# Rebalancing the CIN kernel across engines: layer-0 products formed in place on GpSimd, more whole-fp32 slots, re-sized rings and merged weight setup

A Trainium2 kernel in raw Bass, reviewed for correctness before it was run.

## The reference

~~~python
import numpy as np
import jax
import jax.numpy as jnp
def _softmax(x, axis=-1):
    return jax.nn.softmax(x, axis=axis)
def _gelu(x):
    return jax.nn.gelu(x, approximate=True)
def _silu(x):
    return jax.nn.silu(x)
def _sigmoid(x):
    return jax.nn.sigmoid(x)
def _layernorm(x, axis=-1, eps=1e-05):
    m = jnp.mean(x, axis=axis, keepdims=True)
    v = jnp.var(x, axis=axis, keepdims=True)
    return (x - m) / jnp.sqrt(v + eps)
def _scatter_add(tgt, idx, src, axis=0):
    return tgt.at[idx].add(src)
def _segment_sum(src, seg, n):
    return jax.ops.segment_sum(src, seg, n)
kernel_name = 'mk_rec_standalone_d1_rec_r8_48d5c0'
def setup_inputs(seed: int=0):
    np.random.seed(seed)
    _w = jnp.asarray
    def _rec_inputs():
        import jax
        import jax.numpy as jnp
        _rk = jax.random.key(seed)
        r_cin_inputs = 7.22013e-05 + 1.00017 * jax.random.normal(jax.random.fold_in(_rk, 1), (512, 32, 64), jnp.float32)
        return r_cin_inputs
    r_cin_inputs = _rec_inputs()
    def _L0_rec_setup():
        import jax, jax.numpy as jnp
        import numpy as np
        FIELD = 32
        DIM = 64
        LAYER_SIZE = (128, 128)
        def _cin(x, weights, biases):
            B, F, D = x.shape
            hidden = x
            finals = []
            n_layers = len(weights)
            for i, (w, b) in enumerate(zip(weights, biases)):
                size = w.shape[0]
                z = jnp.einsum('bhd,bfd->bhfd', hidden, x).reshape(B, hidden.shape[1] * F, D)
                y = jnp.einsum('bcd,oc->bod', z, w) + b[None, :, None]
                y = jax.nn.relu(y)
                if i != n_layers - 1:
                    hidden, direct = (y[:, :size // 2, :], y[:, size // 2:, :])
                else:
                    direct = y
                finals.append(direct)
            return jnp.concatenate(finals, axis=1).sum(-1)
        key = jax.random.key(seed)
        ks = jax.random.split(key, 5)
        B = 512
        x = jax.random.normal(ks[0], (B, FIELD, DIM), dtype=jnp.float32)
        field_nums = [FIELD]
        params = {}
        for i, size in enumerate(LAYER_SIZE):
            in_ch = field_nums[-1] * field_nums[0]
            fan = 1.0 / np.sqrt(in_ch)
            params[f'w{i}'] = jax.random.uniform(ks[1 + 2 * i % 4], (size, in_ch), minval=-fan, maxval=fan, dtype=jnp.float32)
            params[f'b{i}'] = jax.random.uniform(ks[2 + 2 * i % 4], (size,), minval=-fan, maxval=fan, dtype=jnp.float32)
            field_nums.append(size // 2)
        return {'cin_inputs': x, 'w0': params['w0'], 'b0': params['b0'], 'w1': params['w1'], 'b1': params['b1']}
    _L0_rec_all = _L0_rec_setup()
    _L0_rec_in = {k: v for k, v in _L0_rec_all.items() if k in ('w0', 'b0', 'w1', 'b1')}
    del _L0_rec_all
    return {'r_cin_inputs': r_cin_inputs, 'L0_rec_w0': _L0_rec_in['w0'], 'L0_rec_b0': _L0_rec_in['b0'], 'L0_rec_w1': _L0_rec_in['w1'], 'L0_rec_b1': _L0_rec_in['b1']}
def reference(r_cin_inputs, L0_rec_w0, L0_rec_b0, L0_rec_w1, L0_rec_b1):
    import jax
    import jax.numpy as jnp
    def _L0_rec_ref(cin_inputs, w0, b0, w1, b1):
        import jax, jax.numpy as jnp
        import numpy as np
        FIELD = 32
        DIM = 64
        LAYER_SIZE = (128, 128)
        def _cin(x, weights, biases):
            B, F, D = x.shape
            hidden = x
            finals = []
            n_layers = len(weights)
            for i, (w, b) in enumerate(zip(weights, biases)):
                size = w.shape[0]
                z = jnp.einsum('bhd,bfd->bhfd', hidden, x).reshape(B, hidden.shape[1] * F, D)
                y = jnp.einsum('bcd,oc->bod', z, w) + b[None, :, None]
                y = jax.nn.relu(y)
                if i != n_layers - 1:
                    hidden, direct = (y[:, :size // 2, :], y[:, size // 2:, :])
                else:
                    direct = y
                finals.append(direct)
            return jnp.concatenate(finals, axis=1).sum(-1)
        return _cin(cin_inputs, [w0, w1], [b0, b1])
    y = _L0_rec_ref(r_cin_inputs, L0_rec_w0, L0_rec_b0, L0_rec_w1, L0_rec_b1)
    return y
_drawn_inputs = setup_inputs
def setup_inputs(seed=0):
    import zlib
    import numpy as np
    out = dict(_drawn_inputs(seed))
    spreads = {}
    factors = {}
    for name, (base, spread) in spreads.items():
        noise = np.random.default_rng([zlib.crc32(name.encode()), seed]).standard_normal(out[name].shape)
        drawn = base * np.exp(spread * noise) if base else spread * noise
        out[name] = jnp.asarray(drawn.astype(out[name].dtype))
    for name, factor in factors.items():
        out[name] = (out[name] * factor).astype(out[name].dtype)
    return out
~~~

## The kernel before

This version passed the check below.

~~~python
from contextlib import ExitStack
import concourse.bass as bass
from concourse import mybir
F32 = mybir.dt.float32
F32R = mybir.dt.float32r
ALU = mybir.AluOpType
ACT = mybir.ActivationFunctionType
AX_X = mybir.AxisListType.X
P = 128
F = 32
HID = 64
C = 1024
BANK = 512
KK = P // F
SLOTS = 10
L0_SLOTS = (0, 2)
L1_SLOTS = tuple(r for r in range(SLOTS) if r not in L0_SLOTS)
NATIVE = (5, 9)
LOW_DVE = (7,)
Z_RING, HL_RING, XB_RING = 5, 4, 2
LEAD = 4
REST_SLOT, XSPLIT_SLOT, RELU1_SLOT, SUM1_SLOT, RELU0_SLOT, SUM0_SLOT = 2, 3, 4, 5, 7, 8
def cin_kernel(nc: bass.Bass, x_rows, w0_fwd, w0_bwd, w1_tiles, b0, b1, out):
    N = x_rows.shape[1]
    D = 64
    NB = N // C
    SB = C // D
    LAST = NB - 1
    NC = C // BANK
    def exists(b, r):
        return 0 <= b <= LAST if r in L1_SLOTS else -1 <= b < LAST
    order = [(b, r) for b in range(-1, NB) for r in range(SLOTS) if exists(b, r)]
    kinds = {
        "all": lambda r: True,
        "cross": lambda r: r in L1_SLOTS,
        "split": lambda r: r not in NATIVE,
        "low_dve": lambda r: r not in NATIVE and r in LOW_DVE,
        "low_pool": lambda r: r not in NATIVE and r not in LOW_DVE,
    }
    per_block = {k: sum(f(r) for r in range(SLOTS)) for k, f in kinds.items()}
    upto = {k: {} for k in kinds}
    for k, f in kinds.items():
        n = 0
        for b, r in order:
            n += f(r)
            upto[k][b, r] = n
    units_of = {k: [u for u in order if f(u[1])] for k, f in kinds.items()}
    assert 2 * per_block["all"] % Z_RING == 0 and 2 * per_block["split"] % HL_RING == 0
    ctx = ExitStack()
    with ctx:
        def sb(name, shape, dt=F32):
            return ctx.enter_context(nc.sbuf_tensor(name, shape, dt))
        def sem(name):
            return ctx.enter_context(nc.semaphore(name))
        w1n = sb("w1n", [P, 2 * len(NATIVE), P])
        w1h = sb("w1h", [P, 16, P], F32R)
        w1l = sb("w1l", [P, 16, P], F32R)
        w0h = sb("w0h", [P, 4, P], F32R)
        w0l = sb("w0l", [P, 4, P], F32R)
        wr = sb("wr", [P, P], F32R)
        pick = sb("pick", [P, 8, P], F32R)
        bias0 = sb("bias0", [P, 1])
        bias1 = sb("bias1", [P, 1])
        x4 = sb("x4", [P, 2, C])
        rot = sb("rot", [P, 2, 2, C])
        rot16 = sb("rot16", [P, C])
        xs = sb("xs", [P, 2, C], F32R)
        z = sb("z", [P, Z_RING, 2, C])
        zh = sb("zh", [P, HL_RING, 2, C], F32R)
        zl = sb("zl", [P, HL_RING, 2, C], F32R)
        zr = sb("zr", [P, C])
        zrs = sb("zrs", [P, C], F32R)
        y0r = sb("y0r", [P, C])
        y1r = sb("y1r", [P, C])
        hid4 = sb("hid4", [P, 2, 2, C])
        sums0 = sb("sums0", [P, N // D])
        sums1 = sb("sums1", [P, N // D])
        y0 = ctx.enter_context(nc.psum_tensor("y0", [P, C], F32))
        y1 = ctx.enter_context(nc.psum_tensor("y1", [P, C], F32))
        xb = ctx.enter_context(nc.psum_tensor("xb", [P, XB_RING, C], F32))
        w0a = z[:, 0, 0, 0:512].rearrange("p (j o) -> p j o", j=4)
        w0b = z[:, 0, 0, 512:1024].rearrange("p (j o) -> p j o", j=4)
        w0s = z[:, 0, 1, 0:512].rearrange("p (j o) -> p j o", j=4)
        ra, rb, rs = z[:, 1, 0, 0:128], z[:, 1, 0, 128:256], z[:, 1, 0, 256:384]
        picks = z[:, 2, 0, :]
        w1 = z[:, 3].rearrange("p a (t o) -> p (a t) o", o=P)
        rl = sb("rl", [P, P], F32R)
        s_w0_in, s_wr_in, s_w1_in, s_b_in = sem("s_w0_in"), sem("s_wr_in"), sem("s_w1_in"), sem("s_b_in")
        s_w0_zero, s_wr_zero = sem("s_w0_zero"), sem("s_wr_zero")
        s_w0_sum, s_w0_high, s_w0_low = sem("s_w0_sum"), sem("s_w0_high"), sem("s_w0_low")
        s_wr_sum, s_wr_high, s_wr_low, s_wr_put = sem("s_wr_sum"), sem("s_wr_high"), sem("s_wr_low"), sem("s_wr_put")
        s_w1_high, s_w1_low = sem("s_w1_high"), sem("s_w1_low")
        s_pick0, s_pick1, s_pick = sem("s_pick0"), sem("s_pick1"), sem("s_pick")
        s_x4_in = [sem("s_x4_in0"), sem("s_x4_in1")]
        s_rot_in = [sem("s_rot_in0"), sem("s_rot_in1")]
        s_rot16_in = sem("s_rot16_in")
        s_hid_in = [sem("s_hid_in0"), sem("s_hid_in1")]
        s_xhigh, s_xsplit = sem("s_xhigh"), sem("s_xsplit")
        s_xb = sem("s_xb")
        s_mult = sem("s_mult")
        s_high = sem("s_high")
        s_low_dve, s_low_pool = sem("s_low_dve"), sem("s_low_pool")
        s_used = sem("s_used")
        s_rest_mult, s_rest_high, s_rest_low, s_rest_used = (
            sem("s_rest_mult"), sem("s_rest_high"), sem("s_rest_low"), sem("s_rest_used"))
        s_relu0, s_relu1, s_sum0, s_sum1 = sem("s_relu0"), sem("s_relu1"), sem("s_sum0"), sem("s_sum1")
        s_out = sem("s_out")
        def blocks(eng, iteration):
            for b in (-1, 0, 1):
                iteration(b, 0)
            with eng.Fori(0, (NB - 4) // 2) as pair:
                iteration(2, pair * 2)
                iteration(3, pair * 2)
            for b in (LAST - 1, LAST):
                iteration(b, 0)
        def count(kind, u, past):
            return upto[kind][u] + per_block[kind] * past
        def wait_unit(eng, s, kind, u, past):
            eng.wait_ge(s, count(kind, u, past))
        def back(kind, u, n):
            i = upto[kind][u] - 1 - n
            return units_of[kind][i] if i >= 0 else None
        def slot_of(kind, u, ring):
            return (upto[kind][u] - 1) % ring
        def wait_low(eng, u, past):
            if u[1] in LOW_DVE:
                wait_unit(eng, s_low_dve, "low_dve", u, past)
            else:
                wait_unit(eng, s_low_pool, "low_pool", u, past)
        block = ctx.enter_context(nc.Block())
        @block.sync
        def _(sp):
            def load(n, past):
                cols = bass.ds(n * C + C * past, C)
                if n >= 1:
                    sp.wait_ge(s_rest_mult, n + past)
                for g in range(KK):
                    sp.dma_start(rot16[g * F:(g + 1) * F, :], x_rows[16:16 + F, cols]).then_inc(s_rot16_in, 16)
                for q in range(2):
                    for g in range(KK):
                        rows = bass.AP(x_rows.tensor, x_rows.offset + g * N, [[N, F], [KK * N, 4], [1, N]])
                        sp.dma_start(rot[g * F:(g + 1) * F, q, :, :],
                                     rows[:, 2 * q:2 * q + 2, cols]).then_inc(s_rot_in[q], 16)
                if n >= 2:
                    sp.wait_ge(s_xsplit, n - 1 + past)
                for g in range(KK):
                    sp.dma_start(x4[g * F:(g + 1) * F, n % 2, :], x_rows[0:F, cols]).then_inc(s_x4_in[n % 2], 16)
            def copy_hidden(n, past):
                sp.wait_ge(s_relu0, n + 1 + past)
                for half in range(2):
                    for g in range(KK):
                        sp.dma_start(hid4[g * F:(g + 1) * F, n % 2, half, :],
                                     y0r[half * F:(half + 1) * F, :]).then_inc(s_hid_in[n % 2], 16)
            sp.dma_start(w0a, w0_fwd[0:512, :].rearrange("(j p) o -> p j o", p=P)).then_inc(s_w0_in, 16)
            sp.wait_ge(s_w0_zero, 1)
            sp.dma_start(w0b[:, 1:4, :], w0_bwd[128:512, :].rearrange("(j p) o -> p j o", p=P)).then_inc(s_w0_in, 16)
            sp.dma_start(w0b[F:P, 0, :], w0_bwd[F:P, :]).then_inc(s_w0_in, 16)
            load(0, 0)
            for g in range(2):
                sp.dma_start(ra[g * F:(g + 1) * F, :], w0_fwd[512:544, :]).then_inc(s_wr_in, 16)
                sp.dma_start(rb[g * F:(g + 1) * F, :], w0_bwd[512:544, :]).then_inc(s_wr_in, 16)
            sp.dma_start(bias0[:, :], b0).then_inc(s_b_in, 16)
            sp.dma_start(bias1[:, :], b1).then_inc(s_b_in, 16)
            sp.dma_start(w1, w1_tiles.rearrange("p (t o) -> p t o", o=P)).then_inc(s_w1_in, 16)
            sp.wait_ge(s_wr_high, 1)
            sp.wait_ge(s_wr_low, 1)
            for g in range(2):
                rows = slice(F * g + 16, F * g + 32)
                sp.dma_start(wr[rows, :].bitcast(F32), rl[rows, :].bitcast(F32)).then_inc(s_wr_put, 16)
            def iteration(b, past):
                if b + 2 <= LAST:
                    load(b + 2, past)
                if b + 1 <= LAST:
                    copy_hidden(b + 1, past)
            blocks(sp, iteration)
            sp.wait_ge(s_sum0, NB)
            sp.dma_start(out[0:HID, :], sums0[HID:P, :]).then_inc(s_out, 16)
            sp.wait_ge(s_sum1, NB)
            sp.dma_start(out[HID:HID + P, :], sums1[:, :]).then_inc(s_out, 16)
            sp.wait_ge(s_out, 32)
        @block.gpsimd
        def _(pool):
            nc.gpsimd.memset(picks, 0.0).then_inc(s_pick0, 1)
            pool.wait_ge(s_pick0, 1)
            for part in range(2):
                v = picks[part * F:(part + 1) * F, :].rearrange("p (t g h) -> p t g h", t=8, g=KK)
                nc.gpsimd.affine_select(out=v, in_=v, compare_op=ALU.not_equal, fill=1.0, base=0,
                                        pattern=[[-KK, 8], [-1, KK], [0, F]],
                                        channel_multiplier=1).then_inc(s_pick1, 1)
            def iteration(b, past):
                for r in range(SLOTS):
                    u = (b, r)
                    if exists(*u) and r not in NATIVE and r not in LOW_DVE:
                        wait_unit(pool, s_high, "split", u, past)
                        s = slot_of("split", u, HL_RING)
                        nc.gpsimd.tensor_tensor(zl[:, s], z[:, slot_of("all", u, Z_RING)], zh[:, s],
                                                ALU.subtract).then_inc(s_low_pool, 1)
            blocks(pool, iteration)
        @block.scalar
        def _(act):
            act.wait_ge(s_w0_sum, 1)
            nc.scalar.activation(w0h[:, :, :], w0s, ACT.Copy).then_inc(s_w0_high, 1)
            act.wait_ge(s_pick1, 2)
            nc.scalar.activation(pick[:, :, :].rearrange("p t o -> p (t o)"), picks, ACT.Copy).then_inc(s_pick, 1)
            act.wait_ge(s_wr_sum, 1)
            act.wait_ge(s_wr_zero, 1)
            nc.scalar.activation(wr[0:2 * F, :], rs[0:2 * F, :], ACT.Copy).then_inc(s_wr_high, 1)
            act.wait_ge(s_w1_in, 16)
            nc.scalar.activation(w1h[:, :, :], w1, ACT.Copy).then_inc(s_w1_high, 1)
            act.wait_ge(s_b_in, 32)
            def relu1(b, past):
                wait_unit(act, s_used, "all", (b, SLOTS - 1), past)
                if b >= 1:
                    act.wait_ge(s_sum1, b + past)
                nc.scalar.activation(y1r[:, :], y1[:, :], ACT.Relu, bias=bias1[:, :]).then_inc(s_relu1, 1)
            def iteration(b, past):
                n = b + 1
                for r in range(SLOTS):
                    u = (b, r)
                    if exists(*u) and r not in NATIVE:
                        wait_unit(act, s_mult, "all", u, past)
                        free = back("split", u, HL_RING)
                        if free:
                            wait_unit(act, s_used, "all", free, past)
                        nc.scalar.activation(zh[:, slot_of("split", u, HL_RING)], z[:, slot_of("all", u, Z_RING)],
                                             ACT.Copy).then_inc(s_high, 1)
                    if r == REST_SLOT and n <= LAST:
                        act.wait_ge(s_rest_mult, n + 1 + past)
                        if n >= 1:
                            act.wait_ge(s_rest_used, n + past)
                        nc.scalar.activation(zrs[:, :], zr[:, :], ACT.Copy).then_inc(s_rest_high, 1)
                    if r == XSPLIT_SLOT and n <= LAST:
                        act.wait_ge(s_x4_in[n % 2], 64 * (n // 2 + 1) + 32 * past)
                        if n >= 2:
                            wait_unit(act, s_xb, "cross", (n - 2, SLOTS - 1), past)
                        nc.scalar.activation(xs[:, n % 2, :], x4[:, n % 2, :], ACT.Copy).then_inc(s_xhigh, 1)
                    if r == RELU1_SLOT and b >= 1:
                        relu1(b - 1, past)
                    if r == RELU0_SLOT and n <= LAST:
                        act.wait_ge(s_rest_used, n + 1 + past)
                        if n >= 1:
                            m = n - 1
                            act.wait_ge(s_hid_in[m % 2], 128 * (m // 2 + 1) + 64 * past)
                            act.wait_ge(s_sum0, n + past)
                        nc.scalar.activation(y0r[:, :], y0[:, :], ACT.Relu, bias=bias0[:, :]).then_inc(s_relu0, 1)
            blocks(act, iteration)
            relu1(LAST, 0)
        @block.vector
        def _(dve):
            nc.vector.memset(w0b[:, 0, :], 0.0).then_inc(s_w0_zero, 1)
            nc.vector.memset(wr[:, :].bitcast(F32), 0.0).then_inc(s_wr_zero, 1)
            dve.wait_ge(s_w0_in, 48)
            nc.vector.tensor_tensor(w0s, w0a, w0b, ALU.add).then_inc(s_w0_sum, 1)
            dve.wait_ge(s_w0_high, 1)
            nc.vector.tensor_tensor(w0l[:, :, :], w0s, w0h[:, :, :], ALU.subtract).then_inc(s_w0_low, 1)
            dve.wait_ge(s_wr_in, 64)
            nc.vector.tensor_tensor(rs[0:2 * F, :], ra[0:2 * F, :], rb[0:2 * F, :], ALU.add).then_inc(s_wr_sum, 1)
            dve.wait_ge(s_wr_high, 1)
            nc.vector.tensor_tensor(rl[0:2 * F, :], rs[0:2 * F, :], wr[0:2 * F, :], ALU.subtract).then_inc(s_wr_low, 1)
            dve.wait_ge(s_w0_low, 1)
            dve.wait_ge(s_wr_low, 1)
            dve.wait_ge(s_pick, 1)
            def low(u, past):
                wait_unit(dve, s_high, "split", u, past)
                s = slot_of("split", u, HL_RING)
                nc.vector.tensor_tensor(zl[:, s], z[:, slot_of("all", u, Z_RING)], zh[:, s],
                                        ALU.subtract).then_inc(s_low_dve, 1)
            def sum1(b, past):
                dve.wait_ge(s_relu1, b + 1 + past)
                nc.vector.tensor_reduce(sums1[:, bass.ds(b * SB + SB * past, SB)],
                                        y1r[:, :].rearrange("p (s d) -> p s d", d=D), AX_X,
                                        ALU.add).then_inc(s_sum1, 1)
            def iteration(b, past):
                n = b + 1
                for r in range(SLOTS):
                    u = (b, r)
                    if exists(*u):
                        free = back("all", u, Z_RING)
                        if free and free[1] in NATIVE:
                            wait_unit(dve, s_used, "all", free, past)
                        elif free:
                            wait_low(dve, free, past)
                        zu = z[:, slot_of("all", u, Z_RING)]
                        if r in L0_SLOTS:
                            q = L0_SLOTS.index(r)
                            dve.wait_ge(s_x4_in[n % 2], 64 * (n // 2 + 1) + 32 * past)
                            dve.wait_ge(s_rot_in[q], 64 * (n + 1) + 64 * past)
                            nc.vector.tensor_tensor(zu, x4[:, n % 2, :].unsqueeze(1).broadcast_to([P, 2, C]),
                                                    rot[:, q], ALU.mult).then_inc(s_mult, 1)
                        else:
                            if r == L1_SLOTS[0]:
                                dve.wait_ge(s_hid_in[b % 2], 128 * (b // 2 + 1) + 64 * past)
                            wait_unit(dve, s_xb, "cross", u, past)
                            xbu = xb[:, slot_of("cross", u, XB_RING), :]
                            nc.vector.tensor_tensor(zu, xbu.unsqueeze(1).broadcast_to([P, 2, C]), hid4[:, b % 2],
                                                    ALU.mult).then_inc(s_mult, 1)
                    if r == REST_SLOT and n <= LAST:
                        dve.wait_ge(s_x4_in[n % 2], 64 * (n // 2 + 1) + 32 * past)
                        dve.wait_ge(s_rot16_in, 64 * (n + 1) + 64 * past)
                        if n >= 1:
                            dve.wait_ge(s_rest_low, n + past)
                        nc.vector.tensor_tensor(zr[:, :], x4[:, n % 2, :], rot16[:, :], ALU.mult).then_inc(s_rest_mult, 1)
                    if r - 1 in LOW_DVE and exists(b, r - 1):
                        low((b, r - 1), past)
                    if r == REST_SLOT + 1 and n <= LAST:
                        dve.wait_ge(s_rest_high, n + 1 + past)
                        nc.vector.tensor_tensor(zrs[F:2 * F, :], zr[F:2 * F, :], zrs[F:2 * F, :],
                                                ALU.subtract).then_inc(s_rest_low, 1)
                    if r == XSPLIT_SLOT + 1 and n <= LAST:
                        dve.wait_ge(s_xhigh, n + 1 + past)
                        nc.vector.tensor_tensor(xs[F:2 * F, n % 2, :], x4[F:2 * F, n % 2, :], xs[F:2 * F, n % 2, :],
                                                ALU.subtract).then_inc(s_xsplit, 1)
                    if r == SUM1_SLOT and b >= 1:
                        sum1(b - 1, past)
                    if r == SUM0_SLOT and n <= LAST:
                        dve.wait_ge(s_relu0, n + 1 + past)
                        nc.vector.tensor_reduce(sums0[HID:P, bass.ds(n * SB + SB * past, SB)],
                                                y0r[HID:P, :].rearrange("p (s d) -> p s d", d=D), AX_X,
                                                ALU.add).then_inc(s_sum0, 1)
                    if b == -1 and r == L0_SLOTS[1]:
                        dve.wait_ge(s_w1_high, 1)
                        for k, native in enumerate(NATIVE):
                            t = L1_SLOTS.index(native)
                            nc.vector.tensor_copy(w1n[:, 2 * k:2 * k + 2, :], w1[:, 2 * t:2 * t + 2, :]).then_inc(s_w1_low, 1)
                        nc.vector.tensor_tensor(w1l[:, :, :], w1, w1h[:, :, :],
                                                ALU.subtract).then_inc(s_w1_low, 1)
                        dve.wait_ge(s_w1_low, 1 + len(NATIVE))
            blocks(dve, iteration)
            sum1(LAST, 0)
        @block.tensor
        def _(pe):
            pe.wait_ge(s_w0_low, 1)
            pe.wait_ge(s_w0_high, 1)
            pe.wait_ge(s_pick, 1)
            def broadcast_x(u, past):
                b, r = u
                t = L1_SLOTS.index(r)
                if t == 0:
                    pe.wait_ge(s_xsplit, b + 1 + past)
                free = back("cross", u, XB_RING)
                if free:
                    wait_unit(pe, s_mult, "all", free, past)
                for c in range(NC):
                    last = nc.tensor.matmul(xb[:, slot_of("cross", u, XB_RING), c * BANK:(c + 1) * BANK],
                                            pick[:, t, :], xs[:, b % 2, c * BANK:(c + 1) * BANK],
                                            start=True, stop=True)
                last.then_inc(s_xb, 1)
            def contract(u, past):
                b, r = u
                if r in L0_SLOTS:
                    q = L0_SLOTS.index(r)
                    y, wh, wl, w, first, final = y0, w0h, w0l, None, q == 0, False
                    tiles = (2 * q, 2 * q + 1)
                    if first and b >= 0:
                        pe.wait_ge(s_relu0, b + 1 + past)
                else:
                    t = L1_SLOTS.index(r)
                    y, wh, wl, w, first, final = y1, w1h, w1l, w1n, t == 0, t == 7
                    tiles = (2 * t, 2 * t + 1)
                    if first and b >= 1:
                        pe.wait_ge(s_relu1, b + past)
                    if first and b == 0:
                        pe.wait_ge(s_w1_high, 1)
                        pe.wait_ge(s_w1_low, 1 + len(NATIVE))
                zs = slot_of("all", u, Z_RING)
                if r in NATIVE:
                    wait_unit(pe, s_mult, "all", u, past)
                    at = 2 * NATIVE.index(r)
                    terms = [(w[:, at + k, :], z[:, zs, k]) for k in range(2)]
                    groups = [terms]
                else:
                    wait_unit(pe, s_high, "split", u, past)
                    s = slot_of("split", u, HL_RING)
                    groups = [[(ww[:, tile, :], zh[:, s, k]) for k, tile in enumerate(tiles) for ww in (wh, wl)],
                              [(wh[:, tile, :], zl[:, s, k]) for k, tile in enumerate(tiles)]]
                for n_group, group in enumerate(groups):
                    if n_group == 1:
                        wait_low(pe, u, past)
                    for n_term, (weights, moving) in enumerate(group):
                        for c in range(NC):
                            last = nc.tensor.matmul(
                                y[:, c * BANK:(c + 1) * BANK], weights, moving[:, c * BANK:(c + 1) * BANK],
                                start=first and n_group == 0 and n_term == 0,
                                stop=final and n_group == len(groups) - 1 and n_term == len(group) - 1)
                last.then_inc(s_used, 1)
            def iteration(b, past):
                n = b + 1
                for r in range(SLOTS):
                    ahead = (b + (r + LEAD) // SLOTS, (r + LEAD) % SLOTS)
                    if ahead[1] in L1_SLOTS and exists(*ahead):
                        broadcast_x(ahead, past)
                    if exists(b, r):
                        contract((b, r), past)
                    if r == REST_SLOT and n <= LAST:
                        if n == 0:
                            pe.wait_ge(s_wr_put, 32)
                            pe.wait_ge(s_wr_high, 1)
                        pe.wait_ge(s_rest_low, n + 1 + past)
                        for c in range(NC):
                            last = nc.tensor.matmul(y0[:, c * BANK:(c + 1) * BANK], wr[:, :],
                                                    zrs[:, c * BANK:(c + 1) * BANK], start=False, stop=True)
                        last.then_inc(s_rest_used, 1)
            blocks(pe, iteration)
def kernel(r_cin_inputs, L0_rec_w0, L0_rec_b0, L0_rec_w1, L0_rec_b1):
    import numpy as np
    import concourse.bacc as bacc
    from concourse.bass_utils import run_bass_kernel_spmd
    x = np.asarray(r_cin_inputs)
    B, F_, D = x.shape
    x = x.transpose(1, 0, 2).reshape(F_, B * D)
    x_rows = np.ascontiguousarray(np.concatenate([x, x[:16]], axis=0))
    w0 = np.asarray(L0_rec_w0).T.reshape(F_, F_, -1)
    i = np.arange(F_)
    near = np.stack([w0[i, (i + k) % F_] for k in range(17)]).reshape(17 * F_, -1)
    far = np.stack([w0[(i + k) % F_, i] for k in range(17)]).reshape(17 * F_, -1)
    w1 = np.asarray(L0_rec_w1).T.reshape(2, 32, 8, 4, -1).transpose(3, 1, 2, 0, 4).reshape(128, -1)
    arrays = {
        "x_rows": x_rows,
        "w0_fwd": np.ascontiguousarray(near),
        "w0_bwd": np.ascontiguousarray(far),
        "w1_tiles": np.ascontiguousarray(w1),
        "b0": np.ascontiguousarray(np.asarray(L0_rec_b0).reshape(-1, 1)),
        "b1": np.ascontiguousarray(np.asarray(L0_rec_b1).reshape(-1, 1)),
    }
    nc = bacc.Bacc("TRN2", target_bir_lowering=False, num_devices=1)
    args = [nc.dram_tensor(name, a.shape, mybir.dt.from_np(a.dtype), kind="ExternalInput").ap()
            for name, a in arrays.items()]
    args.append(nc.dram_tensor("out", (192, B), F32, kind="ExternalOutput").ap())
    cin_kernel(nc, *args)
    r = run_bass_kernel_spmd(nc, [arrays], core_ids=[0])
    return np.ascontiguousarray(r.results[0]["out"].T)
~~~

## The change

The change takes load off the Vector engine by moving the layer-0 products, the 16-offset remainder product and the small high/low subtractions to GpSimd. Layer-0 products are now written in place over the `rot` buffer, so the `z` ring carries only layer-1 units and shrinks to four slots, while the high/low ring grows to five. Five layer-1 slots run as plain fp32 matmuls. Weights are stored per slot as `wh`/`wl` for split slots or `wn` for whole ones, and all of them are prepared before the main loop.

~~~diff
--- before.py
+++ after.py
@@ -12,15 +12,16 @@
 C = 1024
 BANK = 512
 KK = P // F
 SLOTS = 10
-L0_SLOTS = (0, 2)
+L0_SLOTS = (0, 1)
 L1_SLOTS = tuple(r for r in range(SLOTS) if r not in L0_SLOTS)
-NATIVE = (5, 9)
-LOW_DVE = (7,)
-Z_RING, HL_RING, XB_RING = 5, 4, 2
+NATIVE = (3, 5, 6, 8, 9)
+LOW_DVE = (2, 7)
+Z_RING, HL_RING, XB_RING = 4, 5, 2
 LEAD = 4
-REST_SLOT, XSPLIT_SLOT, RELU1_SLOT, SUM1_SLOT, RELU0_SLOT, SUM0_SLOT = 2, 3, 4, 5, 7, 8
+REST_SLOT, XSPLIT_SLOT, RELU1_SLOT, SUM1_SLOT, RELU0_SLOT, SUM0_SLOT = 1, 3, 3, 7, 7, 8
+SPLIT_SLOTS = tuple(r for r in range(SLOTS) if r not in NATIVE)
 def cin_kernel(nc: bass.Bass, x_rows, w0_fwd, w0_bwd, w1_tiles, b0, b1, out):
     N = x_rows.shape[1]
     D = 64
     NB = N // C
@@ -32,8 +33,9 @@
     order = [(b, r) for b in range(-1, NB) for r in range(SLOTS) if exists(b, r)]
     kinds = {
         "all": lambda r: True,
         "cross": lambda r: r in L1_SLOTS,
+        "square": lambda r: r in L0_SLOTS,
         "split": lambda r: r not in NATIVE,
         "low_dve": lambda r: r not in NATIVE and r in LOW_DVE,
         "low_pool": lambda r: r not in NATIVE and r not in LOW_DVE,
     }
@@ -44,20 +46,18 @@
         for b, r in order:
             n += f(r)
             upto[k][b, r] = n
     units_of = {k: [u for u in order if f(u[1])] for k, f in kinds.items()}
-    assert 2 * per_block["all"] % Z_RING == 0 and 2 * per_block["split"] % HL_RING == 0
+    assert 2 * per_block["cross"] % Z_RING == 0 and 2 * per_block["split"] % HL_RING == 0
     ctx = ExitStack()
     with ctx:
         def sb(name, shape, dt=F32):
             return ctx.enter_context(nc.sbuf_tensor(name, shape, dt))
         def sem(name):
             return ctx.enter_context(nc.semaphore(name))
-        w1n = sb("w1n", [P, 2 * len(NATIVE), P])
-        w1h = sb("w1h", [P, 16, P], F32R)
-        w1l = sb("w1l", [P, 16, P], F32R)
-        w0h = sb("w0h", [P, 4, P], F32R)
-        w0l = sb("w0l", [P, 4, P], F32R)
+        wh = sb("wh", [P, len(SPLIT_SLOTS), 2, P], F32R)
+        wl = sb("wl", [P, len(SPLIT_SLOTS), 2, P], F32R)
+        wn = sb("wn", [P, len(NATIVE), 2, P])
         wr = sb("wr", [P, P], F32R)
         pick = sb("pick", [P, 8, P], F32R)
         bias0 = sb("bias0", [P, 1])
         bias1 = sb("bias1", [P, 1])
@@ -83,22 +83,25 @@
         w0s = z[:, 0, 1, 0:512].rearrange("p (j o) -> p j o", j=4)
         ra, rb, rs = z[:, 1, 0, 0:128], z[:, 1, 0, 128:256], z[:, 1, 0, 256:384]
         picks = z[:, 2, 0, :]
         w1 = z[:, 3].rearrange("p a (t o) -> p (a t) o", o=P)
+        def raw(r):
+            if r in L0_SLOTS:
+                return w0s[:, 2 * L0_SLOTS.index(r):2 * L0_SLOTS.index(r) + 2, :]
+            return w1[:, 2 * L1_SLOTS.index(r):2 * L1_SLOTS.index(r) + 2, :]
         rl = sb("rl", [P, P], F32R)
         s_w0_in, s_wr_in, s_w1_in, s_b_in = sem("s_w0_in"), sem("s_wr_in"), sem("s_w1_in"), sem("s_b_in")
         s_w0_zero, s_wr_zero = sem("s_w0_zero"), sem("s_wr_zero")
-        s_w0_sum, s_w0_high, s_w0_low = sem("s_w0_sum"), sem("s_w0_high"), sem("s_w0_low")
+        s_w0_sum, s_w_high, s_w_low, s_w_whole = sem("s_w0_sum"), sem("s_w_high"), sem("s_w_low"), sem("s_w_whole")
         s_wr_sum, s_wr_high, s_wr_low, s_wr_put = sem("s_wr_sum"), sem("s_wr_high"), sem("s_wr_low"), sem("s_wr_put")
-        s_w1_high, s_w1_low = sem("s_w1_high"), sem("s_w1_low")
         s_pick0, s_pick1, s_pick = sem("s_pick0"), sem("s_pick1"), sem("s_pick")
         s_x4_in = [sem("s_x4_in0"), sem("s_x4_in1")]
         s_rot_in = [sem("s_rot_in0"), sem("s_rot_in1")]
         s_rot16_in = sem("s_rot16_in")
         s_hid_in = [sem("s_hid_in0"), sem("s_hid_in1")]
         s_xhigh, s_xsplit = sem("s_xhigh"), sem("s_xsplit")
         s_xb = sem("s_xb")
-        s_mult = sem("s_mult")
+        s_mult, s_square = sem("s_mult"), sem("s_square")
         s_high = sem("s_high")
         s_low_dve, s_low_pool = sem("s_low_dve"), sem("s_low_pool")
         s_used = sem("s_used")
         s_rest_mult, s_rest_high, s_rest_low, s_rest_used = (
@@ -121,13 +124,23 @@
             i = upto[kind][u] - 1 - n
             return units_of[kind][i] if i >= 0 else None
         def slot_of(kind, u, ring):
             return (upto[kind][u] - 1) % ring
+        def wait_formed(eng, u, past):
+            if u[1] in L0_SLOTS:
+                wait_unit(eng, s_square, "square", u, past)
+            else:
+                wait_unit(eng, s_mult, "cross", u, past)
+        def products(u):
+            if u[1] in L0_SLOTS:
+                return rot[:, L0_SLOTS.index(u[1])]
+            return z[:, slot_of("cross", u, Z_RING)]
         def wait_low(eng, u, past):
             if u[1] in LOW_DVE:
                 wait_unit(eng, s_low_dve, "low_dve", u, past)
             else:
                 wait_unit(eng, s_low_pool, "low_pool", u, past)
+        SPLIT0 = sum(r in SPLIT_SLOTS for r in L0_SLOTS)
         block = ctx.enter_context(nc.Block())
         @block.sync
         def _(sp):
             def load(n, past):
@@ -135,8 +148,10 @@
                 if n >= 1:
                     sp.wait_ge(s_rest_mult, n + past)
                 for g in range(KK):
                     sp.dma_start(rot16[g * F:(g + 1) * F, :], x_rows[16:16 + F, cols]).then_inc(s_rot16_in, 16)
+                if n >= 1:
+                    wait_unit(sp, s_used, "all", (n - 2, L0_SLOTS[1]), past)
                 for q in range(2):
                     for g in range(KK):
                         rows = bass.AP(x_rows.tensor, x_rows.offset + g * N, [[N, F], [KK * N, 4], [1, N]])
                         sp.dma_start(rot[g * F:(g + 1) * F, q, :, :],
@@ -186,28 +201,66 @@
                 v = picks[part * F:(part + 1) * F, :].rearrange("p (t g h) -> p t g h", t=8, g=KK)
                 nc.gpsimd.affine_select(out=v, in_=v, compare_op=ALU.not_equal, fill=1.0, base=0,
                                         pattern=[[-KK, 8], [-1, KK], [0, F]],
                                         channel_multiplier=1).then_inc(s_pick1, 1)
+            def settle():
+                pool.wait_ge(*last)
+            def done(instruction, s, value):
+                instruction.then_inc(s, 1)
+                last[:] = [s, value]
+            last = [s_pick1, 2]
+            def low(u, past):
+                wait_unit(pool, s_high, "split", u, past)
+                s = slot_of("split", u, HL_RING)
+                done(nc.gpsimd.tensor_tensor(zl[:, s], products(u), zh[:, s], ALU.subtract),
+                     s_low_pool, count("low_pool", u, past))
             def iteration(b, past):
+                n = b + 1
                 for r in range(SLOTS):
                     u = (b, r)
-                    if exists(*u) and r not in NATIVE and r not in LOW_DVE:
-                        wait_unit(pool, s_high, "split", u, past)
-                        s = slot_of("split", u, HL_RING)
-                        nc.gpsimd.tensor_tensor(zl[:, s], z[:, slot_of("all", u, Z_RING)], zh[:, s],
-                                                ALU.subtract).then_inc(s_low_pool, 1)
+                    if r in L0_SLOTS and exists(*u):
+                        q = L0_SLOTS.index(r)
+                        pool.wait_ge(s_x4_in[n % 2], 64 * (n // 2 + 1) + 32 * past)
+                        pool.wait_ge(s_rot_in[q], 64 * (n + 1) + 64 * past)
+                        done(nc.gpsimd.tensor_tensor(rot[:, q], x4[:, n % 2, :].unsqueeze(1).broadcast_to([P, 2, C]),
+                                                     rot[:, q], ALU.mult), s_square, count("square", u, past))
+                    if r == REST_SLOT and n <= LAST:
+                        pool.wait_ge(s_x4_in[n % 2], 64 * (n // 2 + 1) + 32 * past)
+                        pool.wait_ge(s_rot16_in, 64 * (n + 1) + 64 * past)
+                        if n >= 1:
+                            pool.wait_ge(s_rest_low, n + past)
+                        done(nc.gpsimd.tensor_tensor(zr[:, :], x4[:, n % 2, :], rot16[:, :], ALU.mult),
+                             s_rest_mult, n + 1 + past)
+                    if r - 1 in SPLIT_SLOTS and r - 1 not in LOW_DVE and exists(b, r - 1):
+                        low((b, r - 1), past)
+                    if r == REST_SLOT + 1 and n <= LAST:
+                        pool.wait_ge(s_rest_high, n + 1 + past)
+                        settle()
+                        done(nc.gpsimd.tensor_tensor(zrs[F:2 * F, :], zr[F:2 * F, :], zrs[F:2 * F, :],
+                                                     ALU.subtract), s_rest_low, n + 1 + past)
+                        settle()
+                    if r == XSPLIT_SLOT + 1 and n <= LAST:
+                        pool.wait_ge(s_xhigh, n + 1 + past)
+                        settle()
+                        done(nc.gpsimd.tensor_tensor(xs[F:2 * F, n % 2, :], x4[F:2 * F, n % 2, :],
+                                                     xs[F:2 * F, n % 2, :], ALU.subtract), s_xsplit, n + 1 + past)
+                        settle()
             blocks(pool, iteration)
         @block.scalar
         def _(act):
+            def weights(slots):
+                for r in slots:
+                    if r in SPLIT_SLOTS:
+                        nc.scalar.activation(wh[:, SPLIT_SLOTS.index(r)], raw(r), ACT.Copy).then_inc(s_w_high, 1)
             act.wait_ge(s_w0_sum, 1)
-            nc.scalar.activation(w0h[:, :, :], w0s, ACT.Copy).then_inc(s_w0_high, 1)
+            weights(L0_SLOTS)
             act.wait_ge(s_pick1, 2)
             nc.scalar.activation(pick[:, :, :].rearrange("p t o -> p (t o)"), picks, ACT.Copy).then_inc(s_pick, 1)
             act.wait_ge(s_wr_sum, 1)
             act.wait_ge(s_wr_zero, 1)
             nc.scalar.activation(wr[0:2 * F, :], rs[0:2 * F, :], ACT.Copy).then_inc(s_wr_high, 1)
             act.wait_ge(s_w1_in, 16)
-            nc.scalar.activation(w1h[:, :, :], w1, ACT.Copy).then_inc(s_w1_high, 1)
+            weights(L1_SLOTS)
             act.wait_ge(s_b_in, 32)
             def relu1(b, past):
                 wait_unit(act, s_used, "all", (b, SLOTS - 1), past)
                 if b >= 1:
@@ -217,13 +270,13 @@
                 n = b + 1
                 for r in range(SLOTS):
                     u = (b, r)
                     if exists(*u) and r not in NATIVE:
-                        wait_unit(act, s_mult, "all", u, past)
+                        wait_formed(act, u, past)
                         free = back("split", u, HL_RING)
                         if free:
                             wait_unit(act, s_used, "all", free, past)
-                        nc.scalar.activation(zh[:, slot_of("split", u, HL_RING)], z[:, slot_of("all", u, Z_RING)],
+                        nc.scalar.activation(zh[:, slot_of("split", u, HL_RING)], products(u),
                                              ACT.Copy).then_inc(s_high, 1)
                     if r == REST_SLOT and n <= LAST:
                         act.wait_ge(s_rest_mult, n + 1 + past)
                         if n >= 1:
@@ -250,22 +303,34 @@
             nc.vector.memset(w0b[:, 0, :], 0.0).then_inc(s_w0_zero, 1)
             nc.vector.memset(wr[:, :].bitcast(F32), 0.0).then_inc(s_wr_zero, 1)
             dve.wait_ge(s_w0_in, 48)
             nc.vector.tensor_tensor(w0s, w0a, w0b, ALU.add).then_inc(s_w0_sum, 1)
-            dve.wait_ge(s_w0_high, 1)
-            nc.vector.tensor_tensor(w0l[:, :, :], w0s, w0h[:, :, :], ALU.subtract).then_inc(s_w0_low, 1)
             dve.wait_ge(s_wr_in, 64)
             nc.vector.tensor_tensor(rs[0:2 * F, :], ra[0:2 * F, :], rb[0:2 * F, :], ALU.add).then_inc(s_wr_sum, 1)
+            def weights(slots, before):
+                for r in slots:
+                    if r in NATIVE:
+                        nc.vector.tensor_copy(wn[:, NATIVE.index(r)], raw(r)).then_inc(s_w_whole, 1)
+                    else:
+                        before += 1
+                        dve.wait_ge(s_w_high, before)
+                        k = SPLIT_SLOTS.index(r)
+                        nc.vector.tensor_tensor(wl[:, k], raw(r), wh[:, k], ALU.subtract).then_inc(s_w_low, 1)
+            dve.wait_ge(s_w0_sum, 1)
+            weights(L0_SLOTS, 0)
+            dve.wait_ge(s_wr_sum, 1)
             dve.wait_ge(s_wr_high, 1)
             nc.vector.tensor_tensor(rl[0:2 * F, :], rs[0:2 * F, :], wr[0:2 * F, :], ALU.subtract).then_inc(s_wr_low, 1)
-            dve.wait_ge(s_w0_low, 1)
+            dve.wait_ge(s_w1_in, 16)
+            weights(L1_SLOTS, SPLIT0)
+            dve.wait_ge(s_w_low, len(SPLIT_SLOTS))
+            dve.wait_ge(s_w_whole, len(NATIVE))
             dve.wait_ge(s_wr_low, 1)
             dve.wait_ge(s_pick, 1)
             def low(u, past):
                 wait_unit(dve, s_high, "split", u, past)
                 s = slot_of("split", u, HL_RING)
-                nc.vector.tensor_tensor(zl[:, s], z[:, slot_of("all", u, Z_RING)], zh[:, s],
-                                        ALU.subtract).then_inc(s_low_dve, 1)
+                nc.vector.tensor_tensor(zl[:, s], products(u), zh[:, s], ALU.subtract).then_inc(s_low_dve, 1)
             def sum1(b, past):
                 dve.wait_ge(s_relu1, b + 1 + past)
                 nc.vector.tensor_reduce(sums1[:, bass.ds(b * SB + SB * past, SB)],
                                         y1r[:, :].rearrange("p (s d) -> p s d", d=D), AX_X,
@@ -273,107 +338,74 @@
             def iteration(b, past):
                 n = b + 1
                 for r in range(SLOTS):
                     u = (b, r)
-                    if exists(*u):
-                        free = back("all", u, Z_RING)
+                    if r in L1_SLOTS and exists(*u):
+                        free = back("cross", u, Z_RING)
                         if free and free[1] in NATIVE:
                             wait_unit(dve, s_used, "all", free, past)
                         elif free:
                             wait_low(dve, free, past)
-                        zu = z[:, slot_of("all", u, Z_RING)]
-                        if r in L0_SLOTS:
-                            q = L0_SLOTS.index(r)
-                            dve.wait_ge(s_x4_in[n % 2], 64 * (n // 2 + 1) + 32 * past)
-                            dve.wait_ge(s_rot_in[q], 64 * (n + 1) + 64 * past)
-                            nc.vector.tensor_tensor(zu, x4[:, n % 2, :].unsqueeze(1).broadcast_to([P, 2, C]),
-                                                    rot[:, q], ALU.mult).then_inc(s_mult, 1)
-                        else:
-                            if r == L1_SLOTS[0]:
-                                dve.wait_ge(s_hid_in[b % 2], 128 * (b // 2 + 1) + 64 * past)
-                            wait_unit(dve, s_xb, "cross", u, past)
-                            xbu = xb[:, slot_of("cross", u, XB_RING), :]
-                            nc.vector.tensor_tensor(zu, xbu.unsqueeze(1).broadcast_to([P, 2, C]), hid4[:, b % 2],
-                                                    ALU.mult).then_inc(s_mult, 1)
-                    if r == REST_SLOT and n <= LAST:
-                        dve.wait_ge(s_x4_in[n % 2], 64 * (n // 2 + 1) + 32 * past)
-                        dve.wait_ge(s_rot16_in, 64 * (n + 1) + 64 * past)
-                        if n >= 1:
-                            dve.wait_ge(s_rest_low, n + past)
-                        nc.vector.tensor_tensor(zr[:, :], x4[:, n % 2, :], rot16[:, :], ALU.mult).then_inc(s_rest_mult, 1)
+                        if r == L1_SLOTS[0]:
+                            dve.wait_ge(s_hid_in[b % 2], 128 * (b // 2 + 1) + 64 * past)
+                        wait_unit(dve, s_xb, "cross", u, past)
+                        xbu = xb[:, slot_of("cross", u, XB_RING), :]
+                        nc.vector.tensor_tensor(products(u), xbu.unsqueeze(1).broadcast_to([P, 2, C]), hid4[:, b % 2],
+                                                ALU.mult).then_inc(s_mult, 1)
                     if r - 1 in LOW_DVE and exists(b, r - 1):
                         low((b, r - 1), past)
-                    if r == REST_SLOT + 1 and n <= LAST:
-                        dve.wait_ge(s_rest_high, n + 1 + past)
-                        nc.vector.tensor_tensor(zrs[F:2 * F, :], zr[F:2 * F, :], zrs[F:2 * F, :],
-                                                ALU.subtract).then_inc(s_rest_low, 1)
-                    if r == XSPLIT_SLOT + 1 and n <= LAST:
-                        dve.wait_ge(s_xhigh, n + 1 + past)
-                        nc.vector.tensor_tensor(xs[F:2 * F, n % 2, :], x4[F:2 * F, n % 2, :], xs[F:2 * F, n % 2, :],
-                                                ALU.subtract).then_inc(s_xsplit, 1)
                     if r == SUM1_SLOT and b >= 1:
                         sum1(b - 1, past)
                     if r == SUM0_SLOT and n <= LAST:
                         dve.wait_ge(s_relu0, n + 1 + past)
                         nc.vector.tensor_reduce(sums0[HID:P, bass.ds(n * SB + SB * past, SB)],
                                                 y0r[HID:P, :].rearrange("p (s d) -> p s d", d=D), AX_X,
                                                 ALU.add).then_inc(s_sum0, 1)
-                    if b == -1 and r == L0_SLOTS[1]:
-                        dve.wait_ge(s_w1_high, 1)
-                        for k, native in enumerate(NATIVE):
-                            t = L1_SLOTS.index(native)
-                            nc.vector.tensor_copy(w1n[:, 2 * k:2 * k + 2, :], w1[:, 2 * t:2 * t + 2, :]).then_inc(s_w1_low, 1)
-                        nc.vector.tensor_tensor(w1l[:, :, :], w1, w1h[:, :, :],
-                                                ALU.subtract).then_inc(s_w1_low, 1)
-                        dve.wait_ge(s_w1_low, 1 + len(NATIVE))
             blocks(dve, iteration)
             sum1(LAST, 0)
         @block.tensor
         def _(pe):
-            pe.wait_ge(s_w0_low, 1)
-            pe.wait_ge(s_w0_high, 1)
+            def wait_weights(slots):
+                if any(r in SPLIT_SLOTS for r in slots):
+                    pe.wait_ge(s_w_low, sum(r in SPLIT_SLOTS for r in slots))
+                if any(r in NATIVE for r in slots):
+                    pe.wait_ge(s_w_whole, sum(r in NATIVE for r in slots))
+            wait_weights(L0_SLOTS)
             pe.wait_ge(s_pick, 1)
             def broadcast_x(u, past):
                 b, r = u
                 t = L1_SLOTS.index(r)
                 if t == 0:
                     pe.wait_ge(s_xsplit, b + 1 + past)
                 free = back("cross", u, XB_RING)
                 if free:
-                    wait_unit(pe, s_mult, "all", free, past)
+                    wait_unit(pe, s_mult, "cross", free, past)
                 for c in range(NC):
                     last = nc.tensor.matmul(xb[:, slot_of("cross", u, XB_RING), c * BANK:(c + 1) * BANK],
                                             pick[:, t, :], xs[:, b % 2, c * BANK:(c + 1) * BANK],
                                             start=True, stop=True)
                 last.then_inc(s_xb, 1)
             def contract(u, past):
                 b, r = u
                 if r in L0_SLOTS:
-                    q = L0_SLOTS.index(r)
-                    y, wh, wl, w, first, final = y0, w0h, w0l, None, q == 0, False
-                    tiles = (2 * q, 2 * q + 1)
+                    y, first, final = y0, r == L0_SLOTS[0], False
                     if first and b >= 0:
                         pe.wait_ge(s_relu0, b + 1 + past)
                 else:
-                    t = L1_SLOTS.index(r)
-                    y, wh, wl, w, first, final = y1, w1h, w1l, w1n, t == 0, t == 7
-                    tiles = (2 * t, 2 * t + 1)
+                    y, first, final = y1, r == L1_SLOTS[0], r == L1_SLOTS[-1]
                     if first and b >= 1:
                         pe.wait_ge(s_relu1, b + past)
                     if first and b == 0:
-                        pe.wait_ge(s_w1_high, 1)
-                        pe.wait_ge(s_w1_low, 1 + len(NATIVE))
-                zs = slot_of("all", u, Z_RING)
+                        wait_weights(L0_SLOTS + L1_SLOTS)
                 if r in NATIVE:
-                    wait_unit(pe, s_mult, "all", u, past)
-                    at = 2 * NATIVE.index(r)
-                    terms = [(w[:, at + k, :], z[:, zs, k]) for k in range(2)]
-                    groups = [terms]
+                    wait_formed(pe, u, past)
+                    whole, zu = wn[:, NATIVE.index(r)], products(u)
+                    groups = [[(whole[:, k, :], zu[:, k, :]) for k in range(2)]]
                 else:
                     wait_unit(pe, s_high, "split", u, past)
-                    s = slot_of("split", u, HL_RING)
-                    groups = [[(ww[:, tile, :], zh[:, s, k]) for k, tile in enumerate(tiles) for ww in (wh, wl)],
-                              [(wh[:, tile, :], zl[:, s, k]) for k, tile in enumerate(tiles)]]
+                    s, k_w = slot_of("split", u, HL_RING), SPLIT_SLOTS.index(r)
+                    groups = [[(w[:, k_w, k, :], zh[:, s, k]) for k in range(2) for w in (wh, wl)],
+                              [(wh[:, k_w, k, :], zl[:, s, k]) for k in range(2)]]
                 for n_group, group in enumerate(groups):
                     if n_group == 1:
                         wait_low(pe, u, past)
                     for n_term, (weights, moving) in enumerate(group):
~~~

## The check

The check is the build for the chip, then a run in the instruction-level simulator with its race detector on. The run must end, and the outputs must be finite and agree with the reference within bounds. The ways it can end:

A. it passes
B. a data race: two accesses to the same memory (SBUF, PSUM or DRAM) that nothing orders, a PSUM bank conflict among them
C. a semaphore race: a wait that different increments can meet, or an increment or clear that is not ordered with a wait and can change what the wait sees
D. deadlock or hang: instructions wait on each other for ever, whether the build finds the cycle, the simulator stops, or the run times out
E. NaN or inf turns up in an output or on the way
F. wrong values: finite, but they differ from the reference by more than the check allows
G. a read of memory that was never written or still holds another tile's data, or an access out of bounds
H. the build refuses the kernel: no space, an operand or instruction that the hardware rules do not allow, or a check of the builder such as low-precision accumulation
I. the chip stops the program with an error

## The review, before the run

**`rot`, the riskiest buffer.** The same bytes are now DMA target, GpSimd in-place output, ScalarE input and GpSimd `low` input.
- `load(n)` refills it only after `wait_unit(sp, s_used, "all", (n - 2, L0_SLOTS[1]), past)`. The old contents belong to units (n-2, 0) and (n-2, 1).
- PE's increment for (n-2, 1) follows its waits on `s_high` and `wait_low`, so the ScalarE and GpSimd reads are finished.
- For n=1 the wait is 2, met by the two contracts of b=-1. The last load has n=31 and uses (29, 1), which exists.
- Progress: contract (b,1) needs only data loaded in SP iteration b-1, so there is no cycle.

**`z` ring of 4, cross units only.** Per block, (b,2)…(b,9) take slots 0,1,2,3,0,1,2,3. The waits before overwriting are:
- (b,2): `s_used` of (b-1,6).
- (b,3): `s_low_dve` of (b-1,7).
- (b,4): `s_used` of (b-1,8).
- (b,5): `s_used` of (b-1,9).
- (b,6): `s_low_dve` of (b,2), issued at r=3.
- (b,7): `s_used` of (b,3).
- (b,8): `s_low_pool` of (b,4).
- (b,9): `s_used` of (b,5).

Each is issued before it is needed. The tightest is (b,7): PE reaches contract (b,3) after broadcasting (b,7), which needs `s_mult` of (b,5). That product's own waits are only on the previous block and on a broadcast at r=1.

**`z` as setup scratch.** The Vector engine first writes `z` at (0,2). Before that it waits for `s_w_low` 5, `s_w_whole` 5, `s_wr_low`, `s_pick`, and `s_w_high` up to 5. All scratch readers are finished.

**`zh`/`zl` ring of 5.** There are five split units per block, after an offset of two from b=-1. So (0,4) reuses the slot of (-1,0), and (31,2) that of (30,0). `back` and `slot_of` share one numbering. The loop steps two blocks: 10 % 5 = 0 and 16 % 4 = 0.

**Counts.**
- `s_square` rises 2 per block, `s_mult` 8, `s_high` 5, `s_low_dve` 2, `s_low_pool` 3.
- GpSimd issues lows in the order (b,0), (b,1), (b,4), matching `upto`.
- Vector waits on `s_w_high` run 1,2 and then 3,4,5 from `SPLIT0`=2. PE waits for 2 and then 5/5.

**GpSimd to GpSimd.** The partial-partition subtractions on `zrs` and `xs` are bracketed by `settle()`. `last` is always set earlier in the same iteration, so no loop expression escapes. The `zr` rewrite waits on `s_rest_low`, which follows ScalarE's read.

**`x4` and `rot16`.** The `x4` reload waits on `s_xsplit` n-1. That follows the squares, the remainder product and ScalarE's `xs` copy. The `rot16` reload waits on `s_rest_mult`.

**`hid4`.** `copy_hidden(b+1)` waits on `s_relu0`. ScalarE issues that relu at r=7 only after waiting for the product of (b,7), so block b-1's reads are over.

**PSUM.** `y0` is finished by the remainder matmul at r=1, after both layer-0 slots, and relu0 waits on `s_rest_used`. `y1` starts at slot 2 and stops at slot 9, with `s_relu1` ordering reuse. `xb` waits on `s_mult` two units back. All eight banks are used, as before.

**ScalarE order.** At r=3 the `xs` copy and then relu1(b-1) need only PE work of block b-1. PE's (b,2) waits on that relu, and ScalarE's earlier step at r=2 does not need PE's (b,2).

**Numerics and layout.** `raw(r)` picks the same tile pairs as before. Split terms are unchanged, and more slots are now full fp32.

**Space.** The tensors total about 208,904 bytes per partition, 1 KiB more than before. The Trainium skill's SBUF page gives about 208 KiB usable (212,992 bytes), so it fits with roughly 4 KiB left.

**Least trusted.** The in-place `rot` chain, and the GpSimd partial-partition operations under the race detector. Both close on quoted waits.

A 86%, B 5%, C 2%, D 3%, E 0.5%, F 1%, G 0.5%, H 1.5%, I 0.5%

Forecast: A.

## The result

The version failed with a data race.

~~~text
RaceCondition: Serialization hazard (Pool instruction with Q7 core 0 reading SBUF partitions 32-47 then Pool instruction with Q7 core 2 reading SBUF partitions 32-47): the earlier instruction is Pool instruction #8 and engine Pool is only synchronized with Pool instructions through #5 when the current instruction issues; two Q7 cores both reading, or both writing, the same 16 SBUF partitions at the same time can corrupt data and hang the Pool engine (seen on trn2 hardware). Make the Pool engine wait for the earlier instruction's completion before it issues the current one.
Earlier instruction:
I-338 :  PL TensorScalarAffineSelect out=[dt.float32@z_set+266240:[[8192, 32], [1, 1024]]] in=[R[Pool_val_1065353216_339], dt.float32@z_set+266240:[[8192, 32], [1, 1024]]] base=0 pattern=[[-4, 8], [-1, 4], [0, 32]] channel_multiplier=1 compare_op=AluOpType.not_equal fill_value=nan  update:S[s_pick1]++1
Current instruction:
I-343 :  PL TensorTensor wait:S[s_rot_in0]>=64 out=[dt.float32@rot_set:[[4096, 128], [1, 2048]]] in=[dt.float32@x4_set:[[2048, 128], [0, 2], [1, 1024]], dt.float32@rot_set:[[4096, 128], [1, 2048]]] op=AluOpType.mult  update:S[s_square]++1
~~~

## The repair

A later version passed the same check. Against the failing version:

~~~diff
--- before.py
+++ after.py
@@ -208,6 +208,7 @@
                 instruction.then_inc(s, 1)
                 last[:] = [s, value]
             last = [s_pick1, 2]
+            settle()
             def low(u, past):
                 wait_unit(pool, s_high, "split", u, past)
                 s = slot_of("split", u, HL_RING)
~~~

## Why

**The fault.** GpSimd goes from its setup straight into its main loop without waiting for its own last setup instructions. The setup runs `affine_select` on `picks[part * F:(part + 1) * F, :]`. With `F = 32`, part 1 covers partitions 32-63. Both selects increment `s_pick1`.

The tool's message says that in the earlier instruction Q7 core 0 reads partitions 32-47. So a 32-partition instruction that starts at partition 32 puts its first 16 partitions on core 0, not on core 2. This fits `out=[dt.float32@z_set+266240:[[8192, 32], [1, 1024]]]` only for part 1, because in part 0 core 0 would read partitions 0-15.

The next GpSimd instruction is the layer-0 product at b = -1, r = 0. It covers 128 partitions, so core 2 reads partitions 32-47. Before it stand only these waits:

- `pool.wait_ge(s_x4_in[n % 2], 64 * (n // 2 + 1) + 32 * past)`
- `pool.wait_ge(s_rot_in[q], 64 * (n + 1) + 64 * past)`

With n = 0 and q = 0 both ask for 64, which matches `wait:S[s_rot_in0]>=64`. Both semaphores are raised by the DMAs of `load(0, 0)`. The sync engine issues those after `s_w0_zero` and never waits for `s_pick1`. So when the product issues, nothing shows that the second select has finished.

GpSimd's only earlier wait on itself is `pool.wait_ge(s_pick0, 1)`, which covers the memset. This agrees with "only synchronized with Pool instructions through #5". The message itself gives #8 to the printed select; which instruction carries #5 cannot be counted out from the text.

**No shared bytes.** The select works on `z`; the product works on `x4` and `rot`. The hazard is two Q7 cores on the same 16 SBUF partitions, not two accesses to one address.

**Why the earlier version passed.** There GpSimd's first loop instruction was a subtraction behind `wait_unit(pool, s_high, "split", u, past)`. ScalarE raises `s_high` in its loop, after its prologue has passed `act.wait_ge(s_pick1, 2)`. That indirect chain put both selects before GpSimd's loop. The change put the layer-0 product in front of that subtraction and so lost the chain.

**Why the new helper did not help.** `last = [s_pick1, 2]` records the missing wait, but it is only state. The first `settle()` in the loop comes at r = 2, before the `zrs` subtraction. By then `done` has overwritten `last` several times, so GpSimd never waits on the pair `s_pick1, 2`; only ScalarE does.

**The repair.** One added line, `settle()` directly after `last = [s_pick1, 2]`, becomes `pool.wait_ge(s_pick1, 2)` before the loop. Both increments come from earlier GpSimd instructions, so it cannot block for ever. It makes GpSimd wait for real completion, as the message asks, so it cures the hazard and does not merely hide it.

The four `settle()` calls around the `zrs` and `xs` subtractions are unchanged. So are the in-place `rot` chain, the rings, the counts and the weight setup. The repaired version passes with all of them, so none of them needed a repair; the layer-0 product is one of the reported pair, but not because it writes in place.

**Not settled.** The message names partitions 32-47 only; the same conflict on 48-63 between cores 1 and 3 is likely but not shown. Whether the select and the product would overlap in time is not shown either.

## On a chip

It could do harm: the tool's message says two Q7 cores both reading, or both writing, the same 16 partitions at once can corrupt data and hang the Pool engine, and calls this seen on trn2 hardware. The Trainium skill's GPSIMD Engine Reference supports part of the mechanism, since consecutive Pool instructions are no barrier between the Q7 cores. The harm it describes is stale reads, and it ties core k to partitions 16k to 16k+15, which is not the placement the message gives the select. Whether this kernel would hit the window depends on the first loads landing before the second select ends, which nothing shown measures.

## The review in hindsight

The review forecast A and gave B 5%. The step that fell short is "The partial-partition subtractions on `zrs` and `xs` are bracketed by `settle()`. `last` is always set earlier in the same iteration". Both statements hold, but the review checked no other GpSimd instruction on a partition slice. The two setup `affine_select` calls on `picks[part * F:(part + 1) * F, :]` are slices too, and part 1 starts at partition 32.

From "always set earlier" it concluded, rightly, that no loop expression escapes. The same fact shows that the initial `last = [s_pick1, 2]` is overwritten before any `settle()` reads it. An initial value that no wait ever uses was the visible sign.

The check that was skipped is to list GpSimd's instructions in order across the setup and loop boundary and write down the wait between each pair. Between the second select and the first product stand only `s_x4_in` and `s_rot_in`, which are DMA semaphores. Comparing with the old first wait on `s_high` would have shown an ordering lost.

The closing paragraph did name "the GpSimd partial-partition operations under the race detector" as least trusted. It then dismissed them with "Both close on quoted waits", and no wait had been quoted for the setup selects.

## What to carry to other kernels

When GpSimd instructions cover different partition ranges, list them in program order, setup included, and require a completion wait or an explicit drain between any two that both read, or both write, shared partitions but start at different ones, such as a slice from partition 32 and an instruction on all 128, even if they share no bytes or other instructions stand between them. When work moves to the front of an engine's loop, check which waits of the old first instruction ordered it after the setup, including chains through another engine. A helper that remembers the last instruction gives no ordering by itself: a recorded wait that is overwritten before the helper is called is never made.
